# A change to a kernel

A Trainium2 kernel in Tile for eight cores. Each change is traced through the code before it is run; then its result is given, and at the end why.

## The inputs

From the reference program:

~~~python
kernel_name = 'mk_audio_tower_d1_tok_audfeat2048_r4_898000'
~~~

The reference program's inputs, by name, type and shape, before any split over the cores:

~~~text
x: bfloat16 [64, 750, 1]
L0_tok_W: bfloat16 [512, 128]
L0_tok_b: bfloat16 [512]
L0_attn_Wq: bfloat16 [512, 2048]
L0_attn_bq: bfloat16 [2048]
L0_attn_Wk: bfloat16 [512, 2048]
L0_attn_bk: bfloat16 [2048]
L0_attn_Wv: bfloat16 [512, 2048]
L0_attn_bv: bfloat16 [2048]
L0_attn_Wo: bfloat16 [2048, 512]
L0_attn_bo: bfloat16 [512]
L0_ffn_gate_w: bfloat16 [2816, 512]
L0_ffn_down_w: bfloat16 [512, 1408]
L0_ffn_gate_norm_w: bfloat16 [512]
L0_ffn_down_norm_w: bfloat16 [1408]
~~~

## The kernel

This version passes the check below.

~~~python
import concourse.bass as bass
from concourse import mybir
BF = mybir.dt.bfloat16
F16 = mybir.dt.float16
F32 = mybir.dt.float32
ALU = mybir.AluOpType
ACT = mybir.ActivationFunctionType
AX = mybir.AxisListType
AXES = ("core_a", "core_b", "hbm")
NB = 8
T = 10
D = 512
H = 16
INTER = 1408
GC = 352
DC = 64
NEG = -1.0e30
SCALE = 1.0 / (128.0 ** 0.5)
M16 = 1536.0
EPS = 1e-5
def input_shard_spec():
    return {
        "x": (AXES, None, None),
        "L0_attn_Wq": (None, AXES),
        "L0_attn_Wk": (None, AXES),
        "L0_attn_Wv": (None, AXES),
        "L0_attn_bv": (AXES,),
        "L0_attn_Wo": (AXES, None),
        "L0_ffn_gate_w": (AXES, None),
        "L0_ffn_down_w": (AXES, None),
    }
def kernel(tc, ins, outs):
    nc = tc.nc
    ET = mybir.EngineType
    with (
        tc.sbuf_pool(name="sb", bufs=1) as sb,
        tc.psum_pool(name="pf", bufs=1) as pf,
        tc.psum_pool(name="ps", bufs=4) as ps,
        tc.manual_schedule(engines={ET.PE, ET.Activation, ET.DVE, ET.Pool}),
    ):
        body(tc, nc, ins, outs, sb, pf, ps)
def body(tc, nc, ins, outs, sb, pf, ps):
    vec, act, pe, pool = nc.vector, nc.scalar, nc.tensor, nc.gpsimd
    out = outs[0].rearrange("b t d -> (b t) d")
    def bank(shape, dt=F32):
        return ps.tile(shape, dt, name="bank", tag="bank")
    def tile(shape, dt, name):
        return sb.tile(shape, dt, name=name)
    def row(name):
        return ins[name].rearrange("(o n) -> o n", o=1)
    def mm(o, lhsT, rhs, start, stop=True):
        pe.matmul(o, lhsT, rhs, start=start, stop=stop, skip_group_check=True)
    x8 = tile([NB, 750], BF, "x8")
    W = tile([128, 4, 129], BF, "W")
    brow = tile([1, 512], BF, "brow")
    wq = tile([128, 4, 256], BF, "wq")
    wk = tile([128, 4, 256], BF, "wk")
    gw = tile([88, 4, 512], BF, "gw")
    dw = tile([64, INTER], BF, "dw")
    wv = tile([128, 4, 256], BF, "wv")
    wo = tile([128, 2, 512], BF, "wo")
    cbq = tile([2, 8, 256], BF, "cbq")
    cbk = tile([2, 8, 256], BF, "cbk")
    cv4 = tile([128, 2, 4], BF, "cv4")
    nc.vector.memset(cv4[:], 0.0)
    borow = tile([1, 512], BF, "borow")
    g1 = tile([96, 512], BF, "g1")
    g2r = tile([1, INTER], BF, "g2r")
    ld = nc.sync.dma_start
    ld(out=W[:, :, 0:128], in_=ins["L0_tok_W"].rearrange("(c d) p -> d c p", d=128))
    ld(out=W[:, :, 128:129], in_=ins["L0_tok_b"].rearrange("(c d o) -> d c o", d=128, o=1))
    ld(out=x8[:], in_=ins["x"].rearrange("b s o -> b (s o)"))
    ld(out=wq[:], in_=ins["L0_attn_Wq"].rearrange("(c d) n -> d c n", d=128))
    ld(out=brow[:], in_=row("L0_tok_b"))
    ld(out=gw[:], in_=ins["L0_ffn_gate_w"].rearrange("(r p) k -> p r k", p=88))
    ld(out=wk[:], in_=ins["L0_attn_Wk"].rearrange("(c d) n -> d c n", d=128))
    ld(out=wv[:], in_=ins["L0_attn_Wv"].rearrange("(c d) n -> d c n", d=128))
    ld(out=wo[:], in_=ins["L0_attn_Wo"].rearrange("(h d) n -> d h n", d=128))
    ld(out=cbq[1:2], in_=ins["L0_attn_bq"].rearrange("(o r n) -> o r n", o=1, r=8))
    ld(out=cbk[1:2], in_=ins["L0_attn_bk"].rearrange("(o r n) -> o r n", o=1, r=8))
    ld(out=cv4[:].rearrange("p h j -> p (h j)")[:, 1:8:6], in_=ins["L0_attn_bv"].rearrange("(h d) -> d h", d=128))
    ld(out=borow[:], in_=row("L0_attn_bo"))
    ld(out=g2r[:], in_=row("L0_ffn_down_norm_w"))
    act.preload_act_table(ACT.Exp)
    fillsrc = tile([128, 512], BF, "fillsrc")
    vec.memset(fillsrc[:], 0.0)
    mean_w = tile([128, 128], BF, "mean_w")
    vec.memset(mean_w[:], 1.0 / 512.0)
    ones = tile([1, 128], BF, "ones")
    vec.memset(ones[:], 1.0)
    ones32 = tile([128, 128], F32, "ones32")
    vec.memset(ones32[:], 1.0)
    wsum = tile([128, 3], F32, "wsum")
    vec.memset(wsum[:], 0.0)
    PT96 = tile([128, 3, 32], BF, "PT96")
    vec.memset(PT96[:], 0.0)
    PT80 = tile([128, 96], BF, "PT80")
    vec.memset(PT80[:], 0.0)
    st2 = tile([96, 2], F32, "st2")
    vec.memset(st2[:], 1.0)
    m16 = tile([128, 1], F32, "m16")
    vec.memset(m16[:], M16)
    nm16 = tile([128, 1], F32, "nm16")
    vec.memset(nm16[:], -M16)
    UT = [tile([128, 4, 96], BF, "UT%d" % i) for i in range(4)]
    for u in UT:
        vec.memset(u[:, :, 90:96], 0.0)
    wT = tile([32, 96], BF, "wT")
    vec.memset(wT[:, 90:96], 0.0)
    irep = tile([96, 32], F32, "irep")
    Pblk = tile([96, 3, 128], BF, "Pblk")
    vec.memset(Pblk[:], 0.0)
    ident = tile([128, 128], BF, "ident")
    pool.memset(ident[:], 1.0)
    pool.affine_select(out=ident[:], in_=ident[:], pattern=[[-1, 128]], compare_op=ALU.is_equal,
                       fill=0.0, base=0, channel_multiplier=1)
    dTp = pf.tile([128, 11, DC], BF, name="dTp")
    L = [pf.tile([96, 8, 32], F32, name="L%d" % i) for i in range(2)]
    h2 = pf.tile([96, 512], F32, name="h2")
    def warm(b, n):
        b = b[:] if len(b.shape) == 2 else b[:].rearrange("p h t -> p (h t)")
        for _ in range(n):
            mm(b, mean_w[:, 0:96], fillsrc[:, 0:b.shape[1]], True)
    Mq = tile([128, 256], BF, "Mq")
    Mk = tile([128, 256], BF, "Mk")
    cqrow = tile([1, 256], BF, "cqrow")
    ckrow = tile([1, 256], BF, "ckrow")
    Mqall = tile([128, 8, 256], BF, "Mqall")
    Mkall = tile([128, 8, 256], BF, "Mkall")
    wsgall = tile([128, 8, 2], F32, "wsgall")
    wsdall = tile([128, 8, 1], F32, "wsdall")
    Mvo = [tile([128, 512], BF, "Mvo%d" % i) for i in range(2)]
    Mvoall = [tile([128, 8, 512], BF, "Mvoall%d" % i) for i in range(2)]
    E4 = tile([4, 512], BF, "E4")
    Eall = tile([32, 512], BF, "Eall")
    gT = [tile([128, 4, 176], BF, "gT%d" % i) for i in range(2)]
    gall = [tile([128, 8, 4, 176], BF, "gall%d" % i) for i in range(2)]
    dT = tile([128, 11, DC], BF, "dT")
    dall = tile([128, 8, 11, DC], BF, "dall")
    fin = [tile([80, 256], BF, "fin%d" % i) for i in range(2)]
    finall = [tile([80, 8, 256], BF, "finall%d" % i) for i in range(2)]
    shared = [Mqall[:], Mkall[:], cbq[0:1], cbk[0:1], wsgall[:], wsdall[:], Mvoall[0][:], Mvoall[1][:], Eall[:],
              gall[0][:], gall[1][:], dall[:], finall[0][:], finall[1][:]]
    with tc.collective(replica_groups=[list(range(8))], shared_outs=shared, sems=len(shared)) as cc:
        used = []
        def gather(dst, src, pat="R p f -> S p R f"):
            i = len(used)
            used.append(i)
            inc = cc.remote_dma_broadcast_einops(dst, src, remote_sem=cc.sems[i], repeat=pat)
            return lambda: cc.wait_inc(cc.sems[i], inc, acquire=[dst])
        phalf = tile([128, 1], F32, "phalf")
        pool.memset(phalf[:], 0.5)
        mhalf = tile([128, 1], F32, "mhalf")
        pool.memset(mhalf[:], -0.5)
        mone = tile([128, 1], F32, "mone")
        pool.memset(mone[:], -1.0)
        w32 = tile([96, 8, 2, 2], BF, "w32")
        pool.memset(w32[:], 1.0)
        ident16 = tile([128, 128], F16, "ident16")
        pool.tensor_copy(ident16[:], ident[:])
        repl = tile([32, 3, 32], BF, "repl")
        pool.tensor_copy(repl[:], ident[0:32, 0:32].unsqueeze(1).to_broadcast([32, 3, 32]))
        mask0 = tile([32, 32], BF, "mask0")
        pool.memset(mask0[:], NEG)
        for k in range(T):
            pool.affine_select(out=mask0[:], in_=mask0[:], pattern=[[-1, 32]], compare_op=ALU.not_equal,
                               fill=0.0, base=-3 * k, channel_multiplier=1)
        maskh = tile([32, 8, 32], BF, "maskh")
        pool.tensor_copy(maskh[:], mask0[:].unsqueeze(1).to_broadcast([32, 8, 32]))
        bones = tile([96, 3, 32], BF, "bones")
        pool.memset(bones[:], 1.0)
        pool.affine_select(out=bones[:], in_=bones[:], pattern=[[-32, 3], [0, 32]], compare_op=ALU.is_ge,
                           fill=0.0, base=0, channel_multiplier=1)
        pool.affine_select(out=bones[:], in_=bones[:], pattern=[[32, 3], [0, 32]], compare_op=ALU.is_ge,
                           fill=0.0, base=31, channel_multiplier=-1)
        warm(h2, 5)
        mps = bank([128, 129])
        for c in range(4):
            mm(mps[:], mean_w[:], W[:, c, :], c == 0, c == 3)
        Wc = tile([128, 4, 129], BF, "Wc")
        vec.tensor_tensor(out=Wc[:], in0=W[:], in1=mps[:].unsqueeze(1).to_broadcast([128, 4, 129]), op=ALU.subtract)
        wtp = bank([128, 4, 128], BF)
        for c in range(4):
            pe.transpose(wtp[:, c, :], W[:, c, 0:128], ident[:])
        WT = tile([128, 512], BF, "WT")
        act.copy(WT[:], wtp[:].rearrange("p c d -> p (c d)"))
        xt = bank([128, T, NB], BF)
        for n in range(T):
            pe.transpose(xt[:, n, :], x8[:, 64 * n:64 * n + 128], ident[0:NB, 0:NB])
        vec.tensor_copy(PT96[:, 0:2, 0:30].rearrange("p g (n b) -> p g n b", b=3),
                        xt[:, :, 0:6].rearrange("p n (g b) -> p g n b", g=2))
        vec.tensor_copy(PT96[:, 2, 0:30].rearrange("p (n b) -> p n b", b=3)[:, :, 0:2], xt[:, :, 6:8])
        act.copy(PT80[:, 0:80].rearrange("p (b n) -> p n b", b=NB), xt[:])
        warm(h2, 1)
        vec.tensor_reduce(out=irep[:], in_=ident[0:96, 0:96].rearrange("p (g j) -> p j g", g=3), axis=AX.X, op=ALU.add)
        mq = bank([128, 256])
        for c in range(4):
            mm(mq[:], Wc[:, c, 0:128], wq[:, c, :], c == 0, c == 3)
        vec.tensor_copy(Mq[:], mq[:])
        wait_Mq = gather(Mqall[:], Mq[:])
        mm(h2[:], PT96[:].rearrange("p g t -> p (g t)"), WT[:], True, False)
        mm(h2[:], ones[:, 0:96], brow[:], False)
        gabs = tile([88, 2, 512], BF, "gabs")
        act.activation(out=gabs[:], in_=gw[:, 0:2, :], func=ACT.Abs, accum_out=wsum[0:88, 0:1])
        cqp = bank([1, 256])
        for c in range(4):
            mm(cqp[:], Wc[:, c, 128:129], wq[:, c, :], c == 0)
        act.copy(cqrow[:], cqp[:])
        wait_cq = gather(cbq[0:1], cqrow[:])
        act.activation(out=gabs[:], in_=gw[:, 2:4, :], func=ACT.Abs, accum_out=wsum[0:88, 1:2])
        st = tile([96, 6], F32, "st")
        vec.bn_stats(out=st[:], in_=h2[:])
        mv1 = tile([96, 2], F32, "mv1")
        vec.bn_aggr(out=mv1[:], in_=st[:])
        vec.tensor_scalar(out=mv1[:, 1:2], in0=mv1[:, 1:2], scalar1=EPS, scalar2=None, op0=ALU.add)
        pool.tensor_tensor(out=st2[:, 0:1], in0=mv1[:, 1:2], in1=mhalf[0:96, :], op=ALU.pow)
        rstd = st2[:, 0:1]
        mk = bank([128, 256])
        for c in range(4):
            mm(mk[:], Wc[:, c, 0:128], wk[:, c, :], c == 0, c == 3)
        vec.tensor_copy(Mk[:], mk[:])
        wait_wsg = gather(wsgall[:], wsum[:, 0:2])
        wait_Mk = gather(Mkall[:], Mk[:])
        pool.memset(dw[:, 0:1], 0.0)
        ld(out=dw[:], in_=ins["L0_ffn_down_w"][:, :])
        ld(out=g1[:], in_=row("L0_ffn_gate_norm_w").to_broadcast([96, 512]))
        ptok = bank([96, 128], BF)
        pe.transpose(ptok[:], PT96[:].rearrange("p g t -> p (g t)"), ident[:])
        ckp = bank([1, 256])
        for c in range(4):
            mm(ckp[:], Wc[:, c, 128:129], wk[:, c, :], c == 0)
        act.copy(ckrow[:], ckp[:])
        wait_ck = gather(cbk[0:1], ckrow[:])
        Pn = tile([96, 128], BF, "Pn")
        vec.tensor_scalar(out=Pn[:], in0=ptok[:], scalar1=rstd, scalar2=None, op0=ALU.mult)
        st2b = tile([96, 2], BF, "st2b")
        vec.tensor_copy(st2b[:], st2[:])
        mvT = tile([128, 2, 128], BF, "mvT")
        def mv_mm(h):
            mv = bank([128, 129])
            for c in range(4):
                mm(mv[:], wv[:, c, 128 * h:128 * h + 128], Wc[:, c, :], c == 0, c == 3)
            act.copy(mvT[:, h, :], mv[:, 0:128])
            act.copy(cv4[:, h, 2 * h:2 * h + 1], mv[:, 128:129])
        mv_mm(0)
        pnp = bank([128, 96], BF)
        pe.transpose(pnp[:], Pn[:], ident[0:96, 0:96])
        PnT = tile([128, 90], BF, "PnT")
        vec.tensor_copy(PnT[:].rearrange("p (g t) -> p g t", g=3), pnp[:].rearrange("p (g t) -> p g t", g=3)[:, :, 0:30])
        r2p = bank([2, 96], BF)
        pe.transpose(r2p[:], st2b[:], ident[0:96, 0:96])
        R2 = tile([2, 90], BF, "R2")
        vec.tensor_copy(R2[:].rearrange("p (g t) -> p g t", g=3), r2p[:].rearrange("p (g t) -> p g t", g=3)[:, :, 0:30])
        mv_mm(1)
        wait_Mvo = []
        for h in range(2):
            mo = bank([128, 512])
            mm(mo[:], mvT[:, h, :], wo[:, h, :], True)
            act.copy(Mvo[h][:], mo[:])
            wait_Mvo.append(gather(Mvoall[h][:], Mvo[h][:]))
        dg = tile([96, 32], BF, "dg")
        vec.tensor_scalar(out=dg[:], in0=irep[:], scalar1=rstd, scalar2=None, op0=ALU.mult)
        for g in range(3):
            vec.tensor_copy(Pblk[32 * g:32 * g + 32, g, :], Pn[32 * g:32 * g + 32, :])
        def mean_abs(wait, allt, n, name):
            wait()
            sp = bank([128, allt.shape[1] * allt.shape[2]])
            pe.matmul(sp[:], ones32[:], allt[:].rearrange("p r j -> p (r j)"), start=True, stop=True)
            junk = tile([128, allt.shape[1] * allt.shape[2]], F32, name + "j")
            m = tile([128, 1], F32, name + "m")
            act.activation(out=junk[:], in_=sp[:], func=ACT.Identity, scale=1.0 / n, accum_out=m[:])
            inv = tile([128, 1], F32, name + "i")
            pool.tensor_scalar(out=m[:], in0=m[:], scalar1=EPS, scalar2=None, op0=ALU.max)
            pool.tensor_tensor(out=inv[:], in0=m[:], in1=mone[:], op=ALU.pow)
            return m, inv
        wmg, wig = mean_abs(wait_wsg, wsgall, 2.0 * INTER * D, "g")
        gq = tile([88, 4, 512], F16, "gq")
        for j in range(2):
            pool.tensor_scalar(out=gq[:, 2 * j:2 * j + 2, :], in0=gw[:, 2 * j:2 * j + 2, :], scalar1=wig[0:88, :], scalar2=M16,
                               op0=ALU.mult, op1=ALU.add)
        for i in range(2):
            mm(L[i][:], repl[:].rearrange("p g j -> p (g j)"), maskh[:], True, False)
        warm(h2, 2)
        wait_Mq()
        Q = tile([128, 3, 160, 3], BF, "Q")
        K = tile([128, 2, 8, 90], BF, "K")
        Qv = Q[:].rearrange("p g (n k) b -> p k (g n) b", k=16)
        qb = [bank([128, 4, 90]) for _ in range(4)]
        for blk in range(16):
            mm(qb[blk // 4][:, blk % 4, :], Mqall[:, blk // 2, 128 * (blk % 2):128 * (blk % 2) + 128], PnT[:], blk % 4 == 0, False)
        wait_cq()
        for blk in range(16):
            o = 128 * (blk % 2)
            mm(qb[blk // 4][:, blk % 4, :], cbq[:, blk // 2, o:o + 128], R2[:], False)
        for b4 in range(4):
            src = qb[b4][:].rearrange("p k (m b) -> p k m b", b=3)
            (vec.tensor_copy, act.copy)[b4 % 2](Qv[:, 4 * b4:4 * b4 + 4], src)
        wait_Mk()
        kb = [bank([128, 4, 90]) for _ in range(4)]
        for part in range(2):
            if part == 1:
                wait_ck()
            for b4 in range(4):
                i = b4 // 2
                for k in range(4):
                    r = 4 * (b4 % 2) + k
                    if part == 0:
                        mm(kb[b4][:, k, :], Mkall[:, r, 128 * i:128 * i + 128], PnT[:], k == 0, False)
                    else:
                        mm(kb[b4][:, k, :], cbk[:, r, 128 * i:128 * i + 128], R2[:], False)
        for b4 in range(4):
            e = (vec.tensor_copy, act.copy, act.copy, act.copy)[b4]
            e(K[:, b4 // 2, 4 * (b4 % 2):4 * (b4 % 2) + 4, :], kb[b4][:])
        for i in range(2):
            for r in range(8):
                h = 2 * r + i
                for g in range(3):
                    mm(L[i][32 * g:32 * g + 30, r, 0:30], Q[:, g, h * T:h * T + T, :].rearrange("p t b -> p (t b)"),
                       K[:, i, r, 30 * g:30 * g + 30], False)
        mx = tile([96, 2, 8], F32, "mx")
        Ds = [tile([96, 4, 32], F32, "Ds%d" % i) for i in range(4)]
        Ex = [tile([96, 4, 32], BF, "Ex%d" % i) for i in range(4)]
        sm = tile([96, 2, 8], F32, "sm")
        A = [tile([96, 4, 32], BF, "A%d" % i) for i in range(4)]
        AT = [tile([96, 4, 32], BF, "AT%d" % i) for i in range(4)]
        wtmp = tile([96, 2, 8, 32], F32, "wtmp")
        wred = tile([96, 2, 8], F32, "wred")
        rbc = tile([96, 32], BF, "rbc")
        ub = [None] * 4
        wait_g = [None, None]
        vt, ac = vec.tensor_copy, act.copy
        def sl(ch):
            return ch // 2, slice(4 * (ch % 2), 4 * (ch % 2) + 4)
        def s_exp(ch):
            i, s = sl(ch)
            vec.tensor_reduce(out=mx[:, i, s], in_=L[i][:, s, :], axis=AX.X, op=ALU.max)
            vec.tensor_tensor(out=Ds[ch][:], in0=L[i][:, s, :], in1=mx[:, i, s].unsqueeze(2).to_broadcast([96, 4, 32]), op=ALU.subtract)
            act.activation(out=Ex[ch][:], in_=Ds[ch][:], func=ACT.Exp, scale=SCALE)
        def s_norm(ch):
            i, s = sl(ch)
            vec.tensor_reduce(out=sm[:, i, s], in_=Ex[ch][:], axis=AX.X, op=ALU.add)
            vec.reciprocal(out=sm[:, i, s], in_=sm[:, i, s])
            (pool if ch < 3 else vec).tensor_tensor(out=A[ch][:], in0=Ex[ch][:], op=ALU.mult,
                                                    in1=sm[:, i, s].unsqueeze(2).to_broadcast([96, 4, 32]))
        def s_t(ch):
            vec.transpose(out=AT[ch][:].rearrange("p h t -> p (h t)"), in_=A[ch][:].rearrange("p h t -> p (h t)"))
        def s_w(ch):
            i, s = sl(ch)
            pool.tensor_tensor(out=wtmp[:, i, s], in0=A[ch][:], in1=rbc[:].unsqueeze(1).to_broadcast([96, 4, 32]), op=ALU.mult)
        def u_mm(ch):
            ub[ch] = bank([128, 3, 4, 30])
            for g in range(3):
                mm(ub[ch][:, g], Pblk[:, g, :], AT[ch][:, :, 0:30].rearrange("p h (n b) -> p h b n", b=3), g == 0)
        def u_ev(ch, parts):
            lo = 0
            for e, n in parts:
                e(UT[ch][:, lo:lo + n, 0:90].rearrange("p h (g j) -> p h g j", g=3),
                  ub[ch][:, :, lo:lo + n, :].rearrange("p g h j -> p h g j"))
                lo += n
        def o_mm(ch):
            i, s = sl(ch)
            for k in range(4):
                mm(h2[:], UT[ch][:, k, :], Mvoall[i][:, s.start + k, :], False, False)
        def gate_t(j):
            tp = bank([128, 4, 2, 88], F16)
            for kc in range(4):
                for r in range(2):
                    pe.transpose(tp[:, kc, r, :], gq[:, 2 * j + r, kc * 128:kc * 128 + 128], ident16[0:88, 0:88])
            act.activation(out=gT[j][:], in_=tp[:].rearrange("p a r n -> p a (r n)"), func=ACT.Sign, bias=nm16[:])
            wait_g[j] = gather(gall[j][:], gT[j][:], "R p c f -> S p R c f")
        e4 = bank([4, 512])
        for h in range(2):
            mm(e4[:], cv4[:, h, :], wo[:, h, :], h == 0, h == 1)
        act.copy(E4[:], e4[:])
        wait_E = gather(Eall[:], E4[:], "R p f -> S (R p) f")
        rbp = bank([96, 32])
        mm(rbp[:], bones[:].rearrange("p g j -> p (g j)"), dg[:], True)
        act.copy(rbc[:], rbp[:])
        for kc in range(11):
            pe.transpose(dTp[:, kc, :], dw[:, kc * 128:kc * 128 + 128], ident[0:64, 0:64])
        s_exp(0)
        s_exp(1)
        s_norm(0)
        gate_t(0)
        s_exp(2)
        s_t(0)
        u_mm(0)
        u_ev(0, [(vt, 2), (ac, 2)])
        warm(h2, 2)
        mm(h2[:], PT80[:], WT[:], True, False)
        mm(h2[:], ones[:, 0:96], brow[:], False, False)
        mm(h2[:], ones[:, 0:96], borow[:], False, False)
        s_norm(1)
        s_exp(3)
        wait_Mvo[0]()
        o_mm(0)
        s_t(1)
        u_mm(1)
        u_ev(1, [(ac, 4)])
        s_norm(2)
        o_mm(1)
        gate_t(1)
        s_t(2)
        u_mm(2)
        u_ev(2, [(ac, 4)])
        s_norm(3)
        s_t(3)
        s_w(0)
        s_w(1)
        u_mm(3)
        wait_Mvo[1]()
        o_mm(2)
        u_ev(3, [(vt, 2), (ac, 2)])
        s_w(2)
        s_w(3)
        o_mm(3)
        dabs = tile([128, 11, DC], BF, "dabs")
        act.activation(out=dabs[:], in_=dTp[:], func=ACT.Abs, accum_out=wsum[:, 2:3])
        wait_wsd = gather(wsdall[:], wsum[:, 2:3])
        for i in range(2):
            vec.tensor_reduce(out=wred[:, i], in_=wtmp[:, i], axis=AX.X, op=ALU.add)
            vec.tensor_copy(w32[:, :, i, 0], wred[:, i, :])
        wtp2 = bank([32, 96], BF)
        pe.transpose(wtp2[:], w32[:].rearrange("p r i j -> p (r i j)"), ident[0:96, 0:96])
        vec.tensor_copy(wT[:, 0:90].rearrange("p (g b n) -> p g b n", g=3, b=3),
                        wtp2[:].rearrange("p (g t) -> p g t", g=3)[:, :, 0:30].rearrange("p g (n b) -> p g b n", b=3))
        wait_E()
        mm(h2[:], wT[:], Eall[:], False)
        st3 = tile([96, 6], F32, "st3")
        vec.bn_stats(out=st3[:], in_=h2[:])
        m2 = tile([96, 2], F32, "m2")
        vec.bn_aggr(out=m2[:], in_=st3[:])
        h2s = tile([96, 512], F32, "h2s")
        act.copy(h2s[:], h2[:])
        y1 = tile([96, 512], F32, "y1")
        vec.scalar_tensor_tensor(out=y1[:], in0=h2[:], scalar=m2[:, 0:1], in1=g1[:], op0=ALU.subtract, op1=ALU.mult)
        q1 = tile([96, 1], F32, "q1")
        pool.tensor_scalar(out=q1[:], in0=m2[:, 1:2], scalar1=1.0 + EPS, scalar2=EPS * EPS, op0=ALU.mult, op1=ALU.add)
        pool.tensor_tensor(out=q1[:], in0=q1[:], in1=phalf[0:96, :], op=ALU.pow)
        q1s = tile([96, 1], F32, "q1s")
        pool.tensor_scalar(out=q1s[:], in0=q1[:], scalar1=EPS / 127.0, scalar2=0.0, op0=ALU.mult, op1=ALU.add)
        a1 = tile([96, 1], F32, "a1")
        vec.tensor_reduce(out=a1[:], in_=y1[:], axis=AX.X, op=ALU.max, apply_absolute_value=True)
        t1 = tile([96, 1], F32, "t1")
        vec.tensor_scalar(out=t1[:], in0=a1[:], scalar1=1.0 / 127.0, scalar2=q1s[:], op0=ALU.mult, op1=ALU.max)
        f1 = tile([96, 1], F32, "f1")
        vec.reciprocal(out=f1[:], in_=t1[:])
        xq = tile([96, 512], F16, "xq")
        xT = tile([128, 4, 96], BF, "xT")
        g2 = tile([96, INTER], BF, "g2")
        for k, (lo, hi) in enumerate(((0, 512), (512, 1024), (1024, INTER))):
            gp2 = bank([96, hi - lo])
            mm(gp2[:], ones[:, 0:96], g2r[:, lo:hi], True)
            act.copy(g2[:, lo:hi], gp2[:])
        wmd, wid = mean_abs(wait_wsd, wsdall, 1.0 * INTER * D, "d")
        dz = tile([128, 11, DC], F16, "dz")
        act.activation(out=dz[:], in_=dTp[:], func=ACT.Identity, scale=wid[:], bias=m16[:])
        act.activation(out=dT[:], in_=dz[:], func=ACT.Sign, bias=nm16[:])
        act.preload_act_table(ACT.Silu)
        wait_d = gather(dall[:], dT[:], "R p c f -> S p R c f")
        warm(L[0], 10)
        for j in range(2):
            vec.tensor_scalar(out=xq[:, 256 * j:256 * j + 256], in0=y1[:, 256 * j:256 * j + 256], scalar1=f1[:], scalar2=M16,
                              op0=ALU.mult, op1=ALU.add)
            xp = bank([128, 2, 96], F16)
            for c in range(2):
                pe.transpose(xp[:, c, :], xq[:, 256 * j + 128 * c:256 * j + 128 * c + 128], ident16[0:96, 0:96])
            if j == 0:
                act.activation(out=xT[:, 0:2, :], in_=xp[:], func=ACT.Identity, bias=nm16[:])
            else:
                vec.tensor_scalar(out=xT[:, 2:4, :], in0=xp[:], scalar1=-M16, scalar2=None, op0=ALU.add)
        ag = tile([96, 1], F32, "ag")
        rq1 = tile([96, 1], F32, "rq1")
        vec.reciprocal(out=rq1[:], in_=q1[:])
        vec.tensor_scalar(out=ag[:], in0=t1[:], scalar1=rq1[:], scalar2=wmg[0:96, :], op0=ALU.mult, op1=ALU.mult)
        hh = tile([96, 4, GC], BF, "hh")
        y2 = tile([96, 4, GC], BF, "y2")
        g2v = g2[:].rearrange("p (r n) -> p r n", r=4)
        amx = tile([96, 4], F32, "amx")
        ssq = tile([96, 4], F32, "ssq")
        sq = tile([96, GC], BF, "sq")
        vpre = tile([96, 1], F32, "vpre")
        eag = tile([96, 1], F32, "eag")
        vec.tensor_scalar(out=eag[:], in0=ag[:], scalar1=ag[:], scalar2=1.0 / (EPS * INTER), op0=ALU.mult, op1=ALU.mult)
        vec.reciprocal(out=eag[:], in_=eag[:])
        for st_ in range(4):
            j, rp = st_ // 2, st_ % 2
            if rp == 0:
                wait_g[j]()
            gp = bank([96, 2, 176])
            up = bank([96, 2, 176])
            for c in range(4):
                mm(gp[:], xT[:, c, :], gall[j][:, 2 * rp:2 * rp + 2, c, :], c == 0, c == 3)
            for c in range(4):
                mm(up[:], xT[:, c, :], gall[j][:, 4 + 2 * rp:6 + 2 * rp, c, :], c == 0, c == 3)
            sg = tile([96, 2, 176], F32, "sg%d" % st_)
            hs = hh[:, 2 * rp:2 * rp + 2, 176 * j:176 * j + 176]
            ys = y2[:, 2 * rp:2 * rp + 2, 176 * j:176 * j + 176]
            act.activation(out=sg[:], in_=gp[:], func=ACT.Silu, scale=ag[:])
            vec.tensor_tensor(out=hs, in0=sg[:], in1=up[:], op=ALU.mult)
            act.activation(out=sq[:].rearrange("p (a b) -> p a b", a=2), in_=hs, func=ACT.Square, accum_out=ssq[:, st_:st_ + 1])
            vec.tensor_tensor(out=ys, in0=hs, in1=g2v[:, 2 * rp:2 * rp + 2, 176 * j:176 * j + 176], op=ALU.mult)
            vec.tensor_reduce(out=amx[:, st_:st_ + 1], in_=ys, axis=AX.XY, op=ALU.max, apply_absolute_value=True)
            if st_ == 2:
                vec.tensor_scalar(out=vpre[:], in0=ssq[:, 0:1], scalar1=ssq[:, 1:2], scalar2=eag[:], op0=ALU.add, op1=ALU.add)
                vec.tensor_tensor(out=vpre[:], in0=vpre[:], in1=ssq[:, 2:3], op=ALU.add)
        pw = tile([96, 1], F32, "pw")
        pool.tensor_scalar(out=pw[:], in0=ssq[:, 3:4], scalar1=vpre[:], scalar2=None, op0=ALU.add)
        pool.tensor_tensor(out=pw[:], in0=pw[:], in1=phalf[0:96, :], op=ALU.pow)
        a2 = tile([96, 1], F32, "a2")
        vec.tensor_reduce(out=a2[:], in_=amx[:], axis=AX.X, op=ALU.max)
        vec.tensor_scalar(out=a2[:], in0=a2[:], scalar1=1.0 / 127.0, scalar2=None, op0=ALU.mult)
        t3 = tile([96, 1], F32, "t3")
        vec.tensor_scalar(out=t3[:], in0=pw[:], scalar1=EPS / (127.0 * INTER ** 0.5), scalar2=a2[:], op0=ALU.mult, op1=ALU.max)
        f2 = tile([96, 1], F32, "f2")
        vec.reciprocal(out=f2[:], in_=t3[:])
        hq = tile([96, INTER], F16, "hq")
        y2f = y2[:].rearrange("p r n -> p (r n)")
        hT = tile([128, 11, 96], BF, "hT")
        warm(L[0], 16)
        for k, (lo, hi) in enumerate(((0, 4), (4, 8), (8, 11))):
            vec.tensor_scalar(out=hq[:, 128 * lo:128 * hi], in0=y2f[:, 128 * lo:128 * hi], scalar1=f2[:], scalar2=M16,
                              op0=ALU.mult, op1=ALU.add)
            hp = bank([128, hi - lo, 96], F16)
            for c in range(lo, hi):
                pe.transpose(hp[:, c - lo, :], hq[:, 128 * c:128 * c + 128], ident16[0:96, 0:96])
            if k != 1:
                act.activation(out=hT[:, lo:hi, :], in_=hp[:], func=ACT.Identity, bias=nm16[:])
            else:
                vec.tensor_scalar(out=hT[:, lo:hi, :], in0=hp[:], scalar1=-M16, scalar2=None, op0=ALU.add)
        ad = tile([96, 1], F32, "ad")
        rpw = tile([96, 1], F32, "rpw")
        wmdc = tile([96, 1], F32, "wmdc")
        vec.tensor_scalar(out=wmdc[:], in0=wmd[0:96, :], scalar1=INTER ** 0.5, scalar2=None, op0=ALU.mult)
        vec.reciprocal(out=rpw[:], in_=pw[:])
        vec.tensor_scalar(out=ad[:], in0=t3[:], scalar1=rpw[:], scalar2=wmdc[:], op0=ALU.mult, op1=ALU.mult)
        wait_d()
        ov = out.rearrange("(r i) d -> i r d", r=8)
        waits = []
        for j in range(2):
            op = bank([96, 256])
            for c in range(11):
                mm(op[:], hT[:, c, :], dall[:, 4 * j:4 * j + 4, c, :], c == 0, c == 10)
            vec.scalar_tensor_tensor(out=fin[j][:], in0=op[0:80, :], scalar=ad[0:80, :], in1=h2s[0:80, 256 * j:256 * j + 256],
                                     op0=ALU.mult, op1=ALU.add)
            waits.append(gather(finall[j][:], fin[j][:]))
        for j in range(2):
            waits[j]()
            (nc.sync, nc.scalar)[j].dma_start(out=ov[:, :, 256 * j:256 * j + 256], in_=finall[j][:])
~~~

## The check

Each version is built for the chip and then run in the instruction-level simulator with its race detector on. The run must end, and the outputs must be finite and agree with the reference within bounds. A version can fail by a data race, a semaphore race, a deadlock, NaN or inf, wrong values, a read of memory that it has not written, or a refusal by the build. The simulator fills memory that was never written with NaN and refuses most reads of bytes that still belong to an earlier tile. Tile gives a tile its slot at its first write; tiles of one tag take their slots in the order in which the code first writes them, while other ready work may be reordered; a deadlock over slots is found when the kernel is built.

## Change 1, to the kernel above

~~~diff
--- before.py
+++ after.py
@@ -224,6 +224,15 @@
         pool.memset(dw[:, 0:1], 0.0)
         ld(out=dw[:], in_=ins["L0_ffn_down_w"][:, :])
         ld(out=g1[:], in_=row("L0_ffn_gate_norm_w").to_broadcast([96, 512]))
+        mvT = tile([128, 2, 128], BF, "mvT")
+        def mv_mm(h):
+            mv = bank([128, 129])
+            for c in range(4):
+                mm(mv[:], wv[:, c, 128 * h:128 * h + 128], Wc[:, c, :], c == 0, c == 3)
+            act.copy(mvT[:, h, :], mv[:, 0:128])
+            act.copy(cv4[:, h, 2 * h:2 * h + 1], mv[:, 128:129])
+        mv_mm(0)
+        mv_mm(1)
         ptok = bank([96, 128], BF)
         pe.transpose(ptok[:], PT96[:].rearrange("p g t -> p (g t)"), ident[:])
         ckp = bank([1, 256])
@@ -235,14 +244,6 @@
         vec.tensor_scalar(out=Pn[:], in0=ptok[:], scalar1=rstd, scalar2=None, op0=ALU.mult)
         st2b = tile([96, 2], BF, "st2b")
         vec.tensor_copy(st2b[:], st2[:])
-        mvT = tile([128, 2, 128], BF, "mvT")
-        def mv_mm(h):
-            mv = bank([128, 129])
-            for c in range(4):
-                mm(mv[:], wv[:, c, 128 * h:128 * h + 128], Wc[:, c, :], c == 0, c == 3)
-            act.copy(mvT[:, h, :], mv[:, 0:128])
-            act.copy(cv4[:, h, 2 * h:2 * h + 1], mv[:, 128:129])
-        mv_mm(0)
         pnp = bank([128, 96], BF)
         pe.transpose(pnp[:], Pn[:], ident[0:96, 0:96])
         PnT = tile([128, 90], BF, "PnT")
@@ -251,7 +252,6 @@
         pe.transpose(r2p[:], st2b[:], ident[0:96, 0:96])
         R2 = tile([2, 90], BF, "R2")
         vec.tensor_copy(R2[:].rearrange("p (g t) -> p g t", g=3), r2p[:].rearrange("p (g t) -> p g t", g=3)[:, :, 0:30])
-        mv_mm(1)
         wait_Mvo = []
         for h in range(2):
             mo = bank([128, 512])
@@ -262,25 +262,18 @@
         vec.tensor_scalar(out=dg[:], in0=irep[:], scalar1=rstd, scalar2=None, op0=ALU.mult)
         for g in range(3):
             vec.tensor_copy(Pblk[32 * g:32 * g + 32, g, :], Pn[32 * g:32 * g + 32, :])
-        def mean_abs(wait, allt, n, name):
+        def mean_abs(wait, allt, n, name, P, sp):
             wait()
-            sp = bank([128, allt.shape[1] * allt.shape[2]])
-            pe.matmul(sp[:], ones32[:], allt[:].rearrange("p r j -> p (r j)"), start=True, stop=True)
-            junk = tile([128, allt.shape[1] * allt.shape[2]], F32, name + "j")
-            m = tile([128, 1], F32, name + "m")
-            act.activation(out=junk[:], in_=sp[:], func=ACT.Identity, scale=1.0 / n, accum_out=m[:])
-            inv = tile([128, 1], F32, name + "i")
+            k = allt.shape[1] * allt.shape[2]
+            sp = sp[:, 0:k]
+            pe.matmul(sp, ones32[:, 0:P], allt[:].rearrange("p r j -> p (r j)"), start=True, stop=True, skip_group_check=True)
+            junk = tile([P, k], F32, name + "j")
+            m = tile([P, 1], F32, name + "m")
+            act.activation(out=junk[:], in_=sp, func=ACT.Identity, scale=1.0 / n, accum_out=m[:])
+            inv = tile([P, 1], F32, name + "i")
             pool.tensor_scalar(out=m[:], in0=m[:], scalar1=EPS, scalar2=None, op0=ALU.max)
-            pool.tensor_tensor(out=inv[:], in0=m[:], in1=mone[:], op=ALU.pow)
+            pool.tensor_tensor(out=inv[:], in0=m[:], in1=mone[0:P, :], op=ALU.pow)
             return m, inv
-        wmg, wig = mean_abs(wait_wsg, wsgall, 2.0 * INTER * D, "g")
-        gq = tile([88, 4, 512], F16, "gq")
-        for j in range(2):
-            pool.tensor_scalar(out=gq[:, 2 * j:2 * j + 2, :], in0=gw[:, 2 * j:2 * j + 2, :], scalar1=wig[0:88, :], scalar2=M16,
-                               op0=ALU.mult, op1=ALU.add)
-        for i in range(2):
-            mm(L[i][:], repl[:].rearrange("p g j -> p (g j)"), maskh[:], True, False)
-        warm(h2, 2)
         wait_Mq()
         Q = tile([128, 3, 160, 3], BF, "Q")
         K = tile([128, 2, 8, 90], BF, "K")
@@ -288,6 +281,13 @@
         qb = [bank([128, 4, 90]) for _ in range(4)]
         for blk in range(16):
             mm(qb[blk // 4][:, blk % 4, :], Mqall[:, blk // 2, 128 * (blk % 2):128 * (blk % 2) + 128], PnT[:], blk % 4 == 0, False)
+        wmg, wig = mean_abs(wait_wsg, wsgall, 2.0 * INTER * D, "g", 96, h2)
+        gq = tile([88, 4, 512], F16, "gq")
+        for j in range(2):
+            pool.tensor_scalar(out=gq[:, 2 * j:2 * j + 2, :], in0=gw[:, 2 * j:2 * j + 2, :], scalar1=wig[0:88, :], scalar2=M16,
+                               op0=ALU.mult, op1=ALU.add)
+        for i in range(2):
+            mm(L[i][:], repl[:].rearrange("p g j -> p (g j)"), maskh[:], True, False)
         wait_cq()
         for blk in range(16):
             o = 128 * (blk % 2)
@@ -368,55 +368,51 @@
                     pe.transpose(tp[:, kc, r, :], gq[:, 2 * j + r, kc * 128:kc * 128 + 128], ident16[0:88, 0:88])
             act.activation(out=gT[j][:], in_=tp[:].rearrange("p a r n -> p a (r n)"), func=ACT.Sign, bias=nm16[:])
             wait_g[j] = gather(gall[j][:], gT[j][:], "R p c f -> S p R c f")
+        rbp = bank([96, 32])
+        mm(rbp[:], bones[:].rearrange("p g j -> p (g j)"), dg[:], True)
+        act.copy(rbc[:], rbp[:])
+        s_exp(0)
+        s_exp(1)
+        s_norm(0)
+        s_exp(2)
+        s_t(0)
+        warm(h2, 2)
+        u_mm(0)
+        u_ev(0, [(ac, 4)])
+        s_norm(1)
+        s_exp(3)
+        s_t(1)
+        warm(h2, 1)
+        mm(h2[:], PT80[:], WT[:], True, False)
+        mm(h2[:], ones[:, 0:96], brow[:], False, False)
+        mm(h2[:], ones[:, 0:96], borow[:], False, False)
+        u_mm(1)
+        u_ev(1, [(ac, 4)])
+        wait_Mvo[0]()
+        o_mm(0)
         e4 = bank([4, 512])
         for h in range(2):
             mm(e4[:], cv4[:, h, :], wo[:, h, :], h == 0, h == 1)
         act.copy(E4[:], e4[:])
         wait_E = gather(Eall[:], E4[:], "R p f -> S (R p) f")
-        rbp = bank([96, 32])
-        mm(rbp[:], bones[:].rearrange("p g j -> p (g j)"), dg[:], True)
-        act.copy(rbc[:], rbp[:])
-        for kc in range(11):
-            pe.transpose(dTp[:, kc, :], dw[:, kc * 128:kc * 128 + 128], ident[0:64, 0:64])
-        s_exp(0)
-        s_exp(1)
-        s_norm(0)
-        gate_t(0)
-        s_exp(2)
-        s_t(0)
-        u_mm(0)
-        u_ev(0, [(vt, 2), (ac, 2)])
-        warm(h2, 2)
-        mm(h2[:], PT80[:], WT[:], True, False)
-        mm(h2[:], ones[:, 0:96], brow[:], False, False)
-        mm(h2[:], ones[:, 0:96], borow[:], False, False)
-        s_norm(1)
-        s_exp(3)
-        wait_Mvo[0]()
-        o_mm(0)
-        s_t(1)
-        u_mm(1)
-        u_ev(1, [(ac, 4)])
         s_norm(2)
-        o_mm(1)
-        gate_t(1)
         s_t(2)
+        s_w(0)
+        s_w(1)
         u_mm(2)
         u_ev(2, [(ac, 4)])
         s_norm(3)
         s_t(3)
-        s_w(0)
-        s_w(1)
+        o_mm(1)
         u_mm(3)
-        wait_Mvo[1]()
-        o_mm(2)
         u_ev(3, [(vt, 2), (ac, 2)])
         s_w(2)
         s_w(3)
-        o_mm(3)
-        dabs = tile([128, 11, DC], BF, "dabs")
-        act.activation(out=dabs[:], in_=dTp[:], func=ACT.Abs, accum_out=wsum[:, 2:3])
-        wait_wsd = gather(wsdall[:], wsum[:, 2:3])
+        gate_t(0)
+        wait_Mvo[1]()
+        o_mm(2)
+        for kc in range(11):
+            pe.transpose(dTp[:, kc, :], dw[:, kc * 128:kc * 128 + 128], ident[0:64, 0:64])
         for i in range(2):
             vec.tensor_reduce(out=wred[:, i], in_=wtmp[:, i], axis=AX.X, op=ALU.add)
             vec.tensor_copy(w32[:, :, i, 0], wred[:, i, :])
@@ -424,12 +420,18 @@
         pe.transpose(wtp2[:], w32[:].rearrange("p r i j -> p (r i j)"), ident[0:96, 0:96])
         vec.tensor_copy(wT[:, 0:90].rearrange("p (g b n) -> p g b n", g=3, b=3),
                         wtp2[:].rearrange("p (g t) -> p g t", g=3)[:, :, 0:30].rearrange("p g (n b) -> p g b n", b=3))
+        o_mm(3)
+        gate_t(1)
         wait_E()
         mm(h2[:], wT[:], Eall[:], False)
         st3 = tile([96, 6], F32, "st3")
         vec.bn_stats(out=st3[:], in_=h2[:])
         m2 = tile([96, 2], F32, "m2")
         vec.bn_aggr(out=m2[:], in_=st3[:])
+        act.preload_act_table(ACT.Silu)
+        dabs = tile([128, 11, DC], BF, "dabs")
+        act.activation(out=dabs[:], in_=dTp[:], func=ACT.Abs, accum_out=wsum[:, 2:3])
+        wait_wsd = gather(wsdall[:], wsum[:, 2:3])
         h2s = tile([96, 512], F32, "h2s")
         act.copy(h2s[:], h2[:])
         y1 = tile([96, 512], F32, "y1")
@@ -452,12 +454,6 @@
             gp2 = bank([96, hi - lo])
             mm(gp2[:], ones[:, 0:96], g2r[:, lo:hi], True)
             act.copy(g2[:, lo:hi], gp2[:])
-        wmd, wid = mean_abs(wait_wsd, wsdall, 1.0 * INTER * D, "d")
-        dz = tile([128, 11, DC], F16, "dz")
-        act.activation(out=dz[:], in_=dTp[:], func=ACT.Identity, scale=wid[:], bias=m16[:])
-        act.activation(out=dT[:], in_=dz[:], func=ACT.Sign, bias=nm16[:])
-        act.preload_act_table(ACT.Silu)
-        wait_d = gather(dall[:], dT[:], "R p c f -> S p R c f")
         warm(L[0], 10)
         for j in range(2):
             vec.tensor_scalar(out=xq[:, 256 * j:256 * j + 256], in0=y1[:, 256 * j:256 * j + 256], scalar1=f1[:], scalar2=M16,
@@ -469,6 +465,11 @@
                 act.activation(out=xT[:, 0:2, :], in_=xp[:], func=ACT.Identity, bias=nm16[:])
             else:
                 vec.tensor_scalar(out=xT[:, 2:4, :], in0=xp[:], scalar1=-M16, scalar2=None, op0=ALU.add)
+        wmd, wid = mean_abs(wait_wsd, wsdall, 1.0 * INTER * D, "d", 128, bank([128, 512]))
+        dz = tile([128, 11, DC], F16, "dz")
+        act.activation(out=dz[:], in_=dTp[:], func=ACT.Identity, scale=wid[:], bias=m16[:])
+        act.activation(out=dT[:], in_=dz[:], func=ACT.Sign, bias=nm16[:])
+        wait_d = gather(dall[:], dT[:], "R p c f -> S p R c f")
         ag = tile([96, 1], F32, "ag")
         rq1 = tile([96, 1], F32, "rq1")
         vec.reciprocal(out=rq1[:], in_=q1[:])
~~~

### Trace

1. The hunks, in order.
 - Hunk 1 (after the `g1` load): `mvT`, `mv_mm`, `mv_mm(0)` and `mv_mm(1)` now stand before `ptok`. Touches tag `bank`, `mvT`, `cv4` columns.
 - Hunks 2 and 3: the old definition and the two old calls are removed.
 - Hunk 4: `mean_abs` gains `P` and `sp`, using `ones32[:, 0:P]`, `mone[0:P, :]` and `skip_group_check=True`. The first call, `gq`, the `L` mask matmuls and `warm(h2, 2)` leave this place.
 - Hunk 5: the first call returns between the `Mqall` and `cbq` products, with `96, h2`. `gq` and the `L` masks follow it.
 - Hunk 6: the attention section is reordered: `rbp` first, `e4` after `o_mm(0)`, `gate_t(0)` after `u_ev(3)`, the `dTp` transposes after `o_mm(2)`.
 - Hunk 7: `o_mm(3)` and `gate_t(1)` come after the `wT` copy. `preload_act_table(ACT.Silu)`, `dabs` and the `wsd` gather come after `bn_aggr`.
 - Hunks 8 and 9: the second `mean_abs`, `dz`, `dT` and the `dall` gather move after the `xT` loop, with `128, bank([128, 512])`.

2. Hunk 1 inputs. `mv_mm` reads `wv` (loaded near the top) and `Wc` (written by `vec.tensor_tensor(out=Wc[:]...)` earlier). Outputs are `mvT[:, h, :]` and `cv4[:, h, 2*h:2*h+1]`. Flat `cv4` columns are 0 for h=0 and 4+2=6 for h=1. The bias DMA writes `[:, 1:8:6]`, columns 1 and 7. Is a column lost by the earlier copy? {0, 6} and {1, 7} are disjoint, and the memset precedes both. `mvT` is complete before `mo` reads it.

3. Bank slots through hunk 1. The new order of first writes is mk, mv0, mv1, ptok, ckp, pnp, r2p, mo0, mo1, in four slots. Does ckp (the fifth from mk) need a reader placed after it? It can take mk's slot, read by `vec.tensor_copy(Mk[:], mk[:])`, earlier in the code. pnp can take mv0's, read by two ACT copies directly after the matmuls. r2p can take mv1's, likewise. mo0 can take ptok's, read by the `Pn` line, which waits on `rstd` from Pool, issued earlier still. Each of these readers stands earlier in the code, so no cycle forms.

4. The first `mean_abs`. `qb` holds all four `bank` slots until the `Qv` evictions, which come after this call. A fifth `bank` tile here would wait on those evictions, whose `cbq` matmuls stand behind it in PE order. The changed line instead takes `sp = sp[:, 0:k]` of `h2`, k = 8·2 = 16, shape [96, 16]. The matmul is `ones32[:, 0:96]` (K=128, M=96) by `wsgall` as [128, 16], so the output is [96, 16] fp32 in one bank. Legal, and no slot is taken.

5. What `h2` holds at that time. The first contents, `PT96` by `WT` plus `brow`, are read by `vec.bn_stats(out=st[:], in_=h2[:])` much earlier. Does later code still need them? The residual is formed again by `mm(h2[:], PT80[:], WT[:], True, False)`. Nothing between reads the old h2. The matmul has `start=True`, and the Trainium skill (PSUM) states that such a matmul clears the bits of the bank in the quadrants it writes and overwrites its outputs. Quadrants 0 to 2 are the 96 rows. ACT reads only the 16 written columns.

6. Shapes after the sum. `junk` [96, 16], `m` and `inv` [96, 1], `mone[0:96]`. The users are `wig[0:88, :]` in `gq` and `wmg[0:96, :]` in `ag`: 88 and 96 both fit in 96 rows. With P=128, `wid[:]` scales a 128-row `dz`, and `wmd[0:96, :]` fits. Pool touches SBUF only: `m`, `mone`, `inv`.

7. The `L` masks. They are issued after `gq` and before the score products `mm(L[i][32 * g:...], ..., False)`. Start=True writes all [96, 8, 32], 256 fp32 = 1 KiB, then the scores accumulate on set bits. The order mask, scores, `s_exp` is kept.

8. `h2` as an accumulator after hunk 6. PE order is: `warm(h2, 2)`, u_mm(0), `warm(h2, 1)`, PT80 (start), brow, borow, u_mm(1), o_mm(0), e4, u_mm(2), o_mm(1), u_mm(3), gate_t(0), o_mm(2), dTp, wtp2, o_mm(3), gate_t(1), `wT`·`Eall`. Does a start=True on `h2` fall after PT80? Later fillers are `warm(L[0], 10)` and `warm(L[0], 16)`, on another bank; e4, tp and wtp2 are `bank` tiles. All four o_mm calls add after PT80 and before `bn_stats`. The warm before PT80 overwrites the mean sums only after ACT has read them, a dependency tracked on the tile.

9. Waits in hunk 6. o_mm(0) and o_mm(1) read `Mvoall[0]`, following `wait_Mvo[0]()`. o_mm(2) and o_mm(3) read `Mvoall[1]`, following `wait_Mvo[1]()`. `wait_E()` precedes the `Eall` matmul, and its gather was issued after o_mm(0). `wait_g[j]` is filled by gate_t(j), before the loop that calls it. `wait_wsd` is made before the second `mean_abs` and `wait_d` before its use. Can cores wait on each other in a ring? All run the same order, with each gather ahead of its wait.

10. Semaphore slots. `i = len(used)` follows call order: Mq, cq, wsg, Mk, ck, Mvo0, Mvo1, E, g0, g1, wsd, d, fin0, fin1, fourteen in all. `shared` lists 14 buffers and `sems=len(shared)`. One gather uses each semaphore, so no wait can be met by another gather's increments.

11. Sources of the moved vector and Pool work. `rbc` is copied from `rbp` at the start; s_w(0) and s_w(1) follow s_norm(0) and s_norm(1). s_w(2) and s_w(3) follow s_norm(2) and s_norm(3). `wred` reads `wtmp` after all four, with both halves of each i written. UT[ch] is evicted in full: `(ac, 4)` three times and `(vt, 2), (ac, 2)` for 3, both four heads, before its o_mm.

12. Slots through hunks 6 and 7: rbp, ub0, ub1, e4, ub2, ub3, tp0, wtp2, tp1, gp2 ×3, xp0, xp1, sp, then gp and up. Each is read out within a few lines of its matmul and before the fifth next one is written. For example, ub3 reuses ub0's slot, read by u_ev(0); xp0 reuses tp1's, read by the Sign activation. The `bank([128, 512])` argument is 2 KiB, exactly one bank, first written at its matmul and read by ACT at once.

13. `dTp`. Transposes of `dw` write all 11 blocks ahead of `dabs`; `dz` reads the same bytes later. Nothing else writes `dTp`. `dabs` puts `accum_out` into `wsum[:, 2:3]`, sent by the gather after it. Columns 0 and 1, sent earlier, are not rewritten.

14. The table load. After the Silu preload ACT runs Abs, Copy, Identity and Sign. Could Sign be missing from the active set? The Trainium skill (ScalarE) warns that a missing function gives wrong results without a fault, but states that cheap functions stand in every set and that a compiler pass puts a load before each activation needing one. That costs time at most.

15. Collision in `h2`: ACT's `h2s` copy and DVE's `y1` both read it, and `bn_stats` ran before. These are reads of one tile by two engines in tracked order, and the new `dabs` is on the `dTp` bank.

16. Weighing. The riskiest new access is the weight mean in `h2` while all four `bank` slots are held. It closes on `mm(h2[:], PT80[:], WT[:], True, False)`, which starts the residual afresh, and on the early `bn_stats` read. The slot order, gather count and mask order also close. How `wait_inc` is placed on an engine is not printed, a small remainder. The forecast is that the version passes.

Verdict before the run: it passes the check (chance of passing: 88 in 100).

### Result

The version passed the check.

## Why change 1 passed

A near version deadlocked:

~~~text
concourse.bass_interp.DeadlockException: Deadlock detected!
Tile bank_377 (needed by I-378, InstMatmult from kernel.py::268) is waiting for a slot of tag 'bank' (without tag= or offset=, a tile's tag is its name) of pool 'ps' (bufs=4); all of that tag's slots are held by bank_356, bank_357, bank_358, bank_359.
If the tiles on a line above must be live at the same time, raise bufs= for their tag or give some of them another tag.
Core 0, ins I-381, InstActivation from kernel.py::271 deadlocked waiting for instruction I-378, InstMatmult from kernel.py::268 to complete in instruction I-381
[cut]
~~~

From that version to this one (the hunks that bear on the fault; one other is left out):

~~~diff
--- before.py
+++ after.py
@@ -263,14 +263,15 @@
         for g in range(3):
             vec.tensor_copy(Pblk[32 * g:32 * g + 32, g, :], Pn[32 * g:32 * g + 32, :])
-        def mean_abs(wait, allt, n, name):
+        def mean_abs(wait, allt, n, name, P, sp):
             wait()
-            sp = bank([128, allt.shape[1] * allt.shape[2]])
-            pe.matmul(sp[:], ones32[:], allt[:].rearrange("p r j -> p (r j)"), start=True, stop=True)
-            junk = tile([128, allt.shape[1] * allt.shape[2]], F32, name + "j")
-            m = tile([128, 1], F32, name + "m")
-            act.activation(out=junk[:], in_=sp[:], func=ACT.Identity, scale=1.0 / n, accum_out=m[:])
-            inv = tile([128, 1], F32, name + "i")
+            k = allt.shape[1] * allt.shape[2]
+            sp = sp[:, 0:k]
+            pe.matmul(sp, ones32[:, 0:P], allt[:].rearrange("p r j -> p (r j)"), start=True, stop=True, skip_group_check=True)
+            junk = tile([P, k], F32, name + "j")
+            m = tile([P, 1], F32, name + "m")
+            act.activation(out=junk[:], in_=sp, func=ACT.Identity, scale=1.0 / n, accum_out=m[:])
+            inv = tile([P, 1], F32, name + "i")
             pool.tensor_scalar(out=m[:], in0=m[:], scalar1=EPS, scalar2=None, op0=ALU.max)
-            pool.tensor_tensor(out=inv[:], in0=m[:], in1=mone[:], op=ALU.pow)
+            pool.tensor_tensor(out=inv[:], in0=m[:], in1=mone[0:P, :], op=ALU.pow)
             return m, inv
         wait_Mq()
@@ -281,5 +282,5 @@
         for blk in range(16):
             mm(qb[blk // 4][:, blk % 4, :], Mqall[:, blk // 2, 128 * (blk % 2):128 * (blk % 2) + 128], PnT[:], blk % 4 == 0, False)
-        wmg, wig = mean_abs(wait_wsg, wsgall, 2.0 * INTER * D, "g")
+        wmg, wig = mean_abs(wait_wsg, wsgall, 2.0 * INTER * D, "g", 96, h2)
         gq = tile([88, 4, 512], F16, "gq")
         for j in range(2):
~~~

The riskiest place is the weight mean between the `Mqall` and `cbq` products. The line `qb = [bank([128, 4, 90]) for _ in range(4)]` makes four tiles, and their first products take all four slots of tag `bank`. Those slots come free only after the `Qv` copies, which read sums that the later `cbq` matmuls on PE complete.

The near version made `sp` with `bank(...)` in exactly that place. Its message says bank_377, needed by matmul I-378, waits for a slot while bank_356 to bank_359 hold all four; I-381, an activation, waits for I-378. Counted from the hunk header, line 268 of the near version is the `sp` matmul and line 271 its ACT read; the four holders, with consecutive names, are the tiles of the tag first written just before it, `qb`. PE follows code order under `manual_schedule`, so the `cbq` products stand behind the blocked matmul and the slots never free. Tile found this while building, so no program reached a chip.

The passing line is `mean_abs(wait_wsg, wsgall, 2.0 * INTER * D, "g", 96, h2)`: it takes no slot. `h2` is free then, because `bn_stats` into `st` has read it and `mm(h2[:], PT80[:], WT[:], True, False)` starts the residual afresh. In the kernel before the change the same `bank` call was safe because it stood ahead of `qb`. The deciding rule, four slots per tag, comes from the code and the message.

The trace in hindsight. The forecast was right. Step 4 decided it: it named the four held slots and the fifth tile that the near version then ran into; step 5 closed the reuse of `h2`.

One false step: step 12, "before the fifth next one is written". In its own pair the fourth next tile already reuses the slot: after ub0 come ub1, e4, ub2, ub3. The conclusion stands.

The doubt in step 16 about `wait_inc` closes on a settled fact: by default it executes nothing and holds no engine; later accesses to the `acquire=` buffers wait. Step 9's worry about a ring of waits closes on its own ground: an engine in code order still stops at an access that waits, but every core runs the same order and issues each gather ahead of that access. The recounts of fourteen gathers, 14 shared buffers and k = 16 agree with the code. Step 14's reliance on the back-end pass was not run on a chip.

To carry over. When a call that takes a pool tile moves between the first and last matmul of an accumulation that holds every slot of that tag, check whether the releasing reads need matmuls queued behind it on PE. If it borrows another PSUM tile instead, check that the old contents have been read and that the next accumulation there begins with a start.
